# A change to a kernel

A Trainium2 kernel in raw Bass. Each change is traced through the code before it is run; then its result is given, and at the end why.

## The inputs

The reference program's inputs, by name, type and shape:

~~~text
L0_attn_x: float32 [8, 1024, 256]
L0_attn_W_in: float32 [256, 512]
L0_attn_b_in: float32 [512]
L0_attn_conv_w: float32 [256, 1, 4]
L0_attn_conv_b: float32 [256]
L0_attn_W_bc: float32 [256, 32]
L0_attn_b_bc: float32 [32]
L0_attn_W_dt: float32 [256, 256]
L0_attn_b_dt: float32 [256]
L0_attn_A_log: float32 [256, 16]
L0_attn_D: float32 [256]
L0_attn_W_out: float32 [256, 256]
L0_attn_b_out: float32 [256]
L0_attn_ln_g: float32 [256]
L0_attn_ln_b: float32 [256]
L0_ffn_gate_w: float32 [256, 8]
L0_ffn_w1: float32 [8, 256, 512]
L0_ffn_b1: float32 [8, 512]
L0_ffn_ln1_g: float32 [8, 512]
L0_ffn_ln1_b: float32 [8, 512]
L0_ffn_w2: float32 [8, 512, 256]
L0_ffn_b2: float32 [8, 256]
L0_ffn_ln_g: float32 [256]
L0_ffn_ln_b: float32 [256]
~~~

## The kernel

This version passes the check below. Parts that the changes do not touch are left out, as marked.

~~~python
import numpy as np
import concourse.bass as bass
from concourse import mybir
from contextlib import ExitStack, contextmanager
ALU = mybir.AluOpType
ACT = mybir.ActivationFunctionType
AX = mybir.AxisListType
F32 = mybir.dt.float32
BF16 = mybir.dt.bfloat16
I32 = mybir.dt.int32
BATCH, SEQ, DIM, STATE, TAPS = 8, 1024, 256, 16, 4
EXPERTS, HIDDEN = 8, 512
P = 128
EPS = 1e-5
KD = DIM // P
KH = HIDDEN // P
TOKENS = BATCH * SEQ
TILES = TOKENS // P
CHUNK = 512
TPC = CHUNK // P
CHUNKS = TOKENS // CHUNK
# ... lines 22 to 29 stand in the diff
BLOCKS = EXPERTS * REGION + IDLE_BLOCKS
GROUP = 8
TURNS = TILES // GROUP
PARTS = 3
BC = 2 * STATE
TASKS = ["ssm0", "ssm1", "gate0", "bc", "dt0", "dt1", "gate1", None]
CONV_TURN = TASKS.index("ssm1") + 1
# ... lines 37 to 43 stand in the diff
    def mark(self, ins):
        ins.then_inc(self.sem, 1)
        self.n += 1
    def wait(self):
        self.eng.wait_ge(self.sem, self.base + self.n)
# ... lines 49 to 55 left out
def build_program(nc, x, W_in, b_in, conv_w, conv_b, W_bc, b_bc, W_dt, b_dt, A_log, D_skip, W_out, b_out,
                  ln_g, ln_b, gate_w, w1, b1, ln1_g, ln1_b, w2, b2, fln_g, fln_b, out):
    x = x.rearrange("b t d -> (b t) d")
# ... lines 59 to 65 stand in the diff
    b2_parts_d = nc.dram_tensor("b2_parts_d", [PARTS, EXPERTS * DIM], BF16).ap()
    ctx = ExitStack()
    with ctx:
        def sb(name, shape, dt=F32):
            return ctx.enter_context(nc.sbuf_tensor(name, shape, dt))
# ... lines 71 to 75 left out
        w2_sb = sb("w2_sb", [P, EXPERTS, KH, DIM])
# ... lines 77 to 79 left out
        b2_rows = sb("b2_rows", [PARTS, EXPERTS, DIM], BF16)
# ... lines 81 to 85 left out
        b_in_sb = sb("b_in_sb", [P, 2 * KD])
        conv_w_sb = sb("conv_w_sb", [P, KD, TAPS])
        conv_b_sb = sb("conv_b_sb", [P, KD])
        b_dt_sb = sb("b_dt_sb", [P, KD])
        b_bc_sb = sb("b_bc_sb", [PARTS * BC, 1])
        A_sb = sb("A_sb", [P, KD, STATE])
        D_sb = sb("D_sb", [P, KD])
        diagD = sb("diagD", [P, KD, P])
        ident = sb("ident", [P, P])
        before = sb("before", [P, P])
        ones = sb("ones", [P, P])
        ones_bf = sb("ones_bf", [PARTS, P], BF16)
        pick = sb("pick", [PARTS * BC, STATE, P], BF16)
        eps_col = sb("eps_col", [P, 1])
        half_neg = sb("half_neg", [P, 1])
# ... lines 101 to 103 left out
        b_out_rep = sb("b_out_rep", [P, DIM])
        weight = sb("weight", [P, TILES, 2])
        place = sb("place", [P, TILES, 2], I32)
# ... lines 107 to 113 stand in the diff
            def take(self, *shape):
                n = int(np.prod(shape))
                v = self.tensor[:, self.at:self.at + n]
                self.at += n
                assert self.at <= self.size, (self.at, self.size)
                if len(shape) == 2:
                    return v.rearrange("p (a b) -> p a b", a=shape[0])
                if len(shape) == 3:
                    return v.rearrange("p (a b c) -> p a b c", a=shape[0], b=shape[1])
                return v
# ... lines 124 to 127 left out
        x_conv = scan_area.take(KD, CHUNK)
        dtx = scan_area.take(KD, CHUNK)
        gate_silu = [scan_area.take(KD, CHUNK)]
        dt_sb = [scan_area.take(KD, CHUNK)]
# ... lines 132 to 136 left out
        h_sb = scan_area.take(4, KD, CHUNK)
        scan_more = Carve(sb("more", [P, 7300]), 7300)
        B_rep = [scan_more.take(2, CHUNK) for _ in range(2)]
        xpad = scan_more.take(KD, TAPS - 1 + CHUNK)
        mid = scan_more.take(KD, CHUNK)
        gated = scan_more.take(KD, CHUNK)
        bc_f = scan_more.take(CHUNK)[0:PARTS * BC, :]
        bc_rest = scan_more.take(CHUNK)[0:PARTS * BC, :]
# ... lines 145 to 150 stand in the diff
        e_g0, e_g1, e_b0, e_b1 = (more_again.take(DIM) for _ in range(4))
        estats = [more_again.take(2, 2, 6) for _ in range(END_BUFS)]
# ... lines 153 to 162 left out
        expert_f, block_f = early.take(LOADED), early.take(LOADED)
# ... lines 164 to 172 left out
        result_row, region_shift, place_step = (results.take(TILES, 2) for _ in range(3))
        h_last = sb("h_last", [P, KD, STATE])
# ... lines 175 to 187 stand in the diff
        psY = pb("psY", [P, KD * CHUNK])
        psC = pb("psC", [P, 2 * CHUNK])
        psB = pb("psB", [P, CHUNK])
        psH = pb("psH", [P, HIDDEN])
        psT = pb("psT", [P, HIDDEN])
        psX = pb("psX", [P, HIDDEN])
        psTr = [psH, psT]
        names = """gate_zero w_small w_mamba w_ffn w_end biases_in pads_found pad_fill b_split b_split_out b_rows_in consts_pool zeros_ready
# ... lines 196 to 204 stand in the diff
        S = {n: sem(n) for n in names}
        block = ctx.enter_context(nc.Block())
# ... lines 207 to 216 left out
        for dst, src, n in ((b_in_sb, b_in, 2 * KD), (conv_b_sb, conv_b, KD), (b_dt_sb, b_dt, KD), (D_sb, D_skip, KD)):
# ... lines 218 to 233 left out
        def _(sp):
# ... lines 235 to 280 left out
            def store_tile(u):
                sp.wait_ge(S["y_copied"], u + 1)
                sp.dma_start(sorted_y[bass.ds(u * P, P), :], y_out[:, :]).then_inc(S["y_stored"], 16)
# ... lines 284 to 309 left out
            with sp.Fori(0, BATCH) as b:
                for half in range(2):
                    for pr in range(PAIRS):
# ... lines 313 to 321 left out
                        if pr == TASKS.index("gate1"):
                            sp.wait_ge(S["gate_ready"], 2 * c + 4)
                            load_chunk(c + 2)
            store_mamba(CHUNKS)
# ... lines 326 to 331 stand in the diff
            sp.wait_ge(S["exp_done"], CHUNKS * STATE + 2)
            sp.wait_ge(S["dbx_done"], CHUNKS * STATE + 2 + 2)
            for dst, src in end_loads:
                sp.dma_start(dst, src).then_inc(S["w_end"], 16)
# ... lines 336 to 355 left out
        def _(pool):
# ... lines 357 to 363 left out
            pool.affine_select(out=before[:, :], in_=before[:, :], compare_op=ALU.is_gt, fill=0.0, base=0,
                               pattern=[[1, P]], channel_multiplier=-1).then_inc(S["pool_consts"], 1)
            for r in range(PARTS):
                pool.wait_ge(S["pool_consts"], 5 + r)
                pool.affine_select(out=pick[:, :, :], in_=pick[:, :, :], compare_op=ALU.not_equal, fill=1.0,
                                   base=-(BC * r + STATE), pattern=[[-1, STATE], [0, P]], channel_multiplier=1
                                   ).then_inc(S["pool_consts"], 1)
            pool.memset(ones[:, :], 1.0).then_inc(S["pool_consts"], 1)
# ... lines 372 to 382 stand in the diff
            pool.wait_ge(S["pool_consts"], CONSTS - 1)
            pool.memset(not_first[:, :, 0:1], 0.0).then_inc(S["pool_consts"], 1)
# ... lines 385 to 392 left out
            pool.sem_inc(S["dbx_done"], 2)
            pool.wait_ge(S["scattered"], 16 * 2 * (TILES - FIRST))
            pool.memset(gate_silu[1], 0.0).then_inc(S["gate_zero"], 1)
            pool.memset(h_sb[:, 2:4], 0.0).then_inc(S["gate_zero"], 1)
            def inflow_of(s, n, k, g, chunk):
                par = n // 2 % 2
                pool.wait_ge(S[f"B_loaded{par}"], 16 * (chunk * (PAIRS // 2) + n // 4 + 1))
                pool.wait_ge(S["scan_done"], s + 2 - k)
                if n == 0:
# ... lines 402 to 412 stand in the diff
                for half in range(2):
                    for pr in range(PAIRS):
                        c = b * 2 + half
# ... lines 416 to 426 stand in the diff
            pool.wait_ge(S["dbx_done"], CHUNKS * STATE + 2 + 2)
            pool.wait_ge(S["w_end"], 16 * len(end_loads))
            pool.tensor_tensor(e_b0, e_b0, e_b1, ALU.add).then_inc(S["e_bias"], 1)
# ... lines 430 to 447 left out
        def _(act):
# ... lines 449 to 457 left out
            def exp_of(j):
                act.wait_ge(S["scores_ready"], j + 1)
                nc.scalar.activation(probs, scratch, ACT.Exp).then_inc(S["exp_ready"], 1)
# ... lines 461 to 480 left out
            with act.Fori(0, TURNS - 1) as j:
                root_of(j + 1)
                exp_of(j)
                copy_T(j + 1)
                keep(j + 1)
            exp_of(TURNS - 1)
            act.wait_ge(S["w_small"], W_SMALL)
            nc.scalar.activation(A_sb[:, :, :], A_sb[:, :, :], ACT.Exp).then_inc(S["A_exp"], 1)
            act.wait_ge(S["A_exp"], 1)
            nc.scalar.activation(A_sb[:, :, :], A_sb[:, :, :], ACT.Copy, scale=-1.0).then_inc(S["A_exp"], 1)
            act.wait_ge(S["A_exp"], 2)
            act.sem_inc(S["gelu_done"], 1)
            def decay_of(s, n, k, g, par):
                if n == 0:
                    act.wait_ge(S["dtx_ready"], g + 1)
                act.wait_ge(S["scan_done"], s + 1)
                for hd in range(KD):
                    e = nc.scalar.activation(decay[:, k, hd], dt_sb[par][:, hd], ACT.Exp, scale=A_sb[:, hd, n:n + 1])
# ... lines 499 to 527 stand in the diff
            def soft_exp(g):
                act.wait_ge(S["soft_taken"], 2 * g + 2)
                nc.scalar.activation(mid, mid, ACT.Exp, scale=-1.0).then_inc(S["soft_exp"], 1)
# ... lines 531 to 539 stand in the diff
            act.sem_inc(S["gate_done"], 1)
# ... lines 541 to 543 left out
            with act.Fori(0, BATCH) as b:
                for half in range(2):
                    for pr in range(PAIRS):
                        c = b * 2 + half
                        u = c * PAIRS + pr
                        s = c * STATE + pr * 2
                        g, ahead = c + 1, 1 - half
# ... lines 551 to 575 stand in the diff
                for t in range(2):
                    at = bass.ds((k * END_BUFS + off) * 2 + t, 1)
                    a = nc.scalar.activation(exn[q][:, t, :], ex[q][:, t, :], ACT.Identity, scale=rstd[:, at], bias=shift[:, at])
# ... lines 579 to 583 left out
            def normalise_sums(k, off):
                q = off % END_BUFS
                act.wait_ge(S["e_scale"], k * END_BUFS + off + 1)
                for t in range(2):
                    for l, v in enumerate((er0, er1)):
                        a = nc.scalar.activation(v[q][:, t, :], v[q][:, t, :], ACT.Identity,
                                                 scale=ers[q][:, t, l:l + 1], bias=enm[q][:, t, l:l + 1])
# ... lines 591 to 600 left out
            for p in range(PAIRS_E - END_BUFS, PAIRS_E):
# ... lines 602 to 604 left out
                    normalise_x(0, p + 2)
# ... lines 606 to 612 stand in the diff
            def logits_of(j, q):
# ... lines 614 to 644 left out
            with pe.Fori(0, TURNS - 1) as j:
                transposes(j + 1, True)
            pe.wait_ge(S["w_mamba"], W_MAMBA)
# ... lines 648 to 664 stand in the diff
                for k in range(KD):
                    nc.tensor.matmul(psH[:, :], ffn_xT[:, k, :], w1_sb[:, bass.ds(e, 1), k, :].rearrange("p o h -> p (o h)"),
# ... lines 667 to 679 stand in the diff
                    pe.wait_ge(S["bcp_ready"], g + 1)
# ... lines 681 to 697 stand in the diff
                m.then_inc(S[done], 1)
            def task(name, g):
                hd = int(name[-1]) if name[-1].isdigit() else 0
# ... lines 701 to 712 left out
                sem_of, count = {"ssm0": ("xpad_ready", 2 * g + 1), "ssm1": ("xpad_ready", 2 * g + 2),
                                 "gate0": ("gate_raw", 2 * g + 1), "gate1": ("gate_raw", 2 * g + 2),
                                 "bc": ("bc_taken", g + 1),
                                 "dt0": ("soft_taken", 2 * g + 1), "dt1": ("soft_taken", 2 * g + 2)}[name]
                pe.wait_ge(S[sem_of], count)
            def project_out(c):
                pe.wait_ge(S["y_gated"], c + 1)
                for q in range(TPC):
                    for k in range(KD):
                        m = nc.tensor.matmul(psY[:, q * DIM:(q + 1) * DIM], gated[:, k, q * P:(q + 1) * P], W_out_sb[:, k, :],
                                             start=(k == 0), stop=(k == KD - 1))
                m.then_inc(S["out_ready"], 1)
            order = ["ssm0", "ssm1", "gate0", "gate1", "bc", "dt0", "dt1"]
            for at, name in enumerate(order):
# ... lines 727 to 729 left out
                if name == "bc":
# ... lines 731 to 743 stand in the diff
                        c = b * 2 + half
                        u = c * PAIRS + pr
                        s = c * STATE + pr * 2
# ... lines 747 to 778 stand in the diff
            chain = Chain(dve, S["dve_chain"])
            one = lambda v, shape: v.to_broadcast(shape)
            def hold():
                V.memset(held[:, :], 0.0)
# ... lines 783 to 792 left out
            def step(ins):
                chain.mark(ins)
                chain.wait()
# ... lines 796 to 889 left out
            def keep_last(u, n):
                buf = 2 * (n // 2 % 2)
                dve.wait_ge(S["scan_done"], 2 * u + 2 + 2)
                chain.mark(V.tensor_copy(h_last[:, :, n:n + 2].rearrange("p h n -> p n h"), h_sb[:, buf:buf + 2, :, CHUNK - 1]))
            def times_C(u, n, k, half):
                s = 2 * u + k
                h = h_sb[:, 2 * (n // 2 % 2) + k]
                dve.wait_ge(S["scan_done"], s + 2 + 1)
                if half == 0 and k == 0:
                    chain.wait()
                dve.wait_ge(S["repC_ready"], s + 1)
                V.tensor_tensor(h, h, psC[:, k * CHUNK:(k + 1) * CHUNK].rearrange("p (a t) -> p a t", a=1)
                                .to_broadcast([P, KD, CHUNK]), ALU.mult).then_inc(S["hC_done"], 1)
            def hidden_stats(u):
# ... lines 904 to 914 stand in the diff
                if zero:
# ... lines 916 to 938 stand in the diff
                V.tensor_tensor(mo_stage[:, :].rearrange("p (q d) -> p q d", q=TPC), psY[:, :].rearrange("p (q d) -> p q d", q=TPC),
                                b_out_rep[:, :].rearrange("p (q d) -> p q d", q=1).to_broadcast([P, TPC, DIM]), ALU.add
                                ).then_inc(S["mo_copied"], 1)
            def convolve(g, hd):
                dve.wait_ge(S["xpad_ready"], 2 * g + hd + 1)
                for t in range(TAPS):
                    src, w = xpad[:, hd, t:t + CHUNK], conv_w_sb[:, hd, t:t + 1]
                    if t == 0:
                        a = V.tensor_scalar(mid[:, hd], src, w, conv_b_sb[:, hd:hd + 1], ALU.mult, ALU.add)
                    else:
                        chain.wait()
                        a = V.scalar_tensor_tensor(mid[:, hd], src, w, mid[:, hd], ALU.mult, ALU.add)
                    if t == TAPS - 1 and hd == KD - 1:
# ... lines 952 to 968 stand in the diff
                chain.wait()
# ... lines 970 to 976 stand in the diff
            dve.wait_ge(S["w_small"], W_SMALL)
            for hd in range(KD):
# ... lines 979 to 993 stand in the diff
            step(V.tensor_tensor(row_base[:, :], row_next[:, :], row_base[:, :], ALU.subtract))
# ... lines 995 to 1001 left out
            step(V.tensor_tensor(slot_cmp[0:1], slots[0:1, :].rearrange("p (t o) -> p t o", o=1).to_broadcast(shape),
# ... lines 1003 to 1015 stand in the diff
            chain.wait()
            chain.mark(V.tensor_scalar(region_shift, result_row, float(REGION * P), None, ALU.is_ge))
            chain.wait()
            chain.mark(V.tensor_scalar(region_shift, region_shift, skipped[:, 0:1], None, ALU.mult))
            chain.wait()
# ... lines 1021 to 1028 left out
            chain.wait()
            chain.mark(V.tensor_scalar(result_row, result_row, float(LAG * P), None, ALU.add))
            chain.wait()
            V.tensor_copy(place_y[:, :, :], result_row).then_inc(S["results_placed"], 1)
            dve.wait_ge(S["results_placed"], 1)
# ... lines 1034 to 1040 stand in the diff
                        for pr in range(PAIRS):
                            c = b * 2 + half
                            u = c * PAIRS + pr
                            g, ahead = c + 1, 1 - half
                            scan_of(u, pr * 2, 0, half)
# ... lines 1046 to 1076 stand in the diff
            two = lambda v: v.rearrange("p (o d) -> p o d", o=1).to_broadcast([P, 2, DIM])
# ... lines 1078 to 1144 left out
        args.append(nc.dram_tensor(name, a.shape, _mybir.dt.from_np(a.dtype), kind="ExternalInput").ap())
# ... lines 1146 to 1149 left out
~~~

## The check

Each version is built for the chip and then run in the instruction-level simulator with its race detector on. The run must end, and the outputs must be finite and agree with the reference within bounds. A version can fail by a data race, a semaphore race, a deadlock, NaN or inf, wrong values, a read of memory that it has not written, or a refusal by the build. The simulator fills memory that was never written with NaN and refuses most reads of bytes that still belong to an earlier tile.

## Change 1, to the kernel above

~~~diff
--- before.py
+++ after.py
@@ -22,8 +22,9 @@
 PAIRS = STATE // 2
 SORTED = 2 * TILES + EXPERTS
 LAG = 2
+AHEAD = 1
 REGION = TILES + 1
-FFN_TURNS = SORTED + LAG
+FFN_TURNS = SORTED
 MAMBA_TURNS = CHUNKS * PAIRS
 LOADED = FFN_TURNS + 2
 IDLE_BLOCKS = LOADED - 2 * TILES
@@ -37,7 +38,7 @@
 GATE_TURN = 3
 DT_TAKEN = TASKS.index("dt1") + 1
 END_BUFS = 4
-CONSTS = 23
+CONSTS = 22
 class Chain:
     def __init__(self, eng, sem):
         self.eng, self.sem, self.base, self.n = eng, sem, 0, 0
@@ -59,7 +60,7 @@
     out = out.rearrange("b t d -> (b t) d")
     xnT_d = nc.dram_tensor("xnT_d", [CHUNKS + 2, P, KD * CHUNK], F32).ap()
     sorted_x = nc.dram_tensor("sorted_x", [BLOCKS * P, DIM], F32).ap()
-    sorted_y = nc.dram_tensor("sorted_y", [FFN_TURNS * P, DIM], F32).ap()
+    sorted_y = nc.dram_tensor("sorted_y", [(FFN_TURNS + LAG) * P, DIM], F32).ap()
     mamba_d = nc.dram_tensor("mamba_d", [TOKENS + CHUNK, DIM], F32).ap()
     B_rows_d = nc.dram_tensor("B_rows_d", [CHUNKS + 1, STATE, CHUNK], F32).ap()
     b1_parts_d = nc.dram_tensor("b1_parts_d", [PARTS, EXPERTS * HIDDEN], BF16).ap()
@@ -107,7 +108,7 @@
         place_y = sb("place_y", [P, TILES, 2], I32)
         pad_row = sb("pad_row", [1, EXPERTS], I32)
         row_of = sb("row_of", [1, LOADED], I32)
-        expert_of = sb("expert_of", [1, LOADED + LAG], I32)
+        expert_of = sb("expert_of", [1, LOADED + AHEAD], I32)
         class Carve:
             def __init__(self, tensor, size):
                 self.tensor, self.size, self.at = tensor, size, 0
@@ -145,6 +146,7 @@
         bc_parts = [scan_more.take(CHUNK // 2)[0:PARTS * BC, :].bitcast(BF16) for _ in range(2)]
         bc_mid = scan_more.take(CHUNK // 2)[0:PARTS * BC, :].bitcast(BF16)
         mo_stage = sb("mo_stage", [P, KD * CHUNK])
+        y_sb = sb("y_sb", [P, TPC, DIM])
         end_area = Carve(area, TILES * DIM)
         ex, emo, ey1, ey2, exn, er0, er1, eo = ([end_area.take(2, DIM) for _ in range(END_BUFS)] for _ in range(8))
         more_again = Carve(scan_more.tensor, 7300)
@@ -175,13 +177,13 @@
         xin = sb("xin", [P, DIM])
         ffn_xT = sb("ffn_xT", [P, KD, P])
         h_norm = sb("h_norm", [P, HIDDEN])
-        h_T = sb("h_T", [P, KH, P])
+        h_T = sb("h_T", [P, 2, KH, P])
         y_out = sb("y_out", [P, DIM])
         stats = sb("stats", [P, GROUP, 6])
         turn_mv = sb("turn_mv", [P, GROUP, 2])
         hstats = sb("hstats", [P, 6])
         hmv = sb("hmv", [P, 2])
-        hve = sb("hve", [P, 1])
+        hln = sb("hln", [P, 1])
         held = sb("held", [P, 1])
         hrs = sb("hrs", [P, 1])
         tiles_of, tiles_end, skipped = (sb(f"te{i}", [P, EXPERTS]) for i in range(3))
@@ -196,9 +198,9 @@
             zero_fill x_in ve_ready sqrt_ready xn_ready tr_ready T_copied logits_done xT_store0 xT_store1
             scores_ready exp_ready chosen_ready counts_ready logits_taken placed xn_kept tables_ready results_placed scattered_first scattered dve_chain A_exp diag_ready
             xT_loaded ssm_ready gate_ready xpad_free xpad_ready gate_raw gate_done conv_ready xc_ready bc_ready
-            bc_taken dt_ready bcp_ready soft_taken soft_exp soft_ready dtx_ready seed_done B_stored B_loaded0 B_loaded1 repC_ready
-            exp_done dbx_done scan_done hC_done sum_done y_gated out_ready mo_copied mo_stored
-            xin_loaded xin_T xT_copied h_ready bn_done var_ready ve_h rstd_ready norm_done hT_done gelu_done
+            bc_taken bc_rest_ready bc_mid_ready dt_ready bcp_ready soft_taken soft_exp soft_ready dtx_ready seed_done B_stored B_loaded0 B_loaded1 repC_ready
+            exp_done dbx_done scan_done hC_done sum_done y_taken yT_ready y_gated out_ready mo_copied mo_stored
+            xin_loaded xin_T xT_copied h_ready bn_done var_ready hln_ready rstd_ready norm_done hT_done gelu_done
             y_ready y_copied y_stored pool_consts
             e_bias e_xb e_mamba exn_ready e_chain e_var e_sqrt e_scale e_norm""".split()
         names += [f"{n}{q}" for n in ("ex_in", "ey_in", "e_done", "e_store") for q in range(END_BUFS)]
@@ -326,6 +328,8 @@
             with sp.Fori(MAMBA_TURNS, FFN_TURNS) as u:
                 load_tile(u + 2)
                 store_tile(u)
+            for u in range(FFN_TURNS, FFN_TURNS + LAG):
+                store_tile(u)
             sp.wait_ge(S["xin_loaded"], 16 * LOADED)
             sp.wait_ge(S["xT_loaded"], 16 * (CHUNKS + 2))
             sp.wait_ge(S["mo_stored"], 16 * (CHUNKS + 1) + 16)
@@ -372,11 +376,10 @@
             pool.memset(ones_bf[:, :], 1.0).then_inc(S["pool_consts"], 1)
             pool.memset(eps_col[:, :], EPS).then_inc(S["pool_consts"], 1)
             pool.memset(half_neg[:, :], -0.5).then_inc(S["pool_consts"], 1)
-            pool.memset(h_norm[:, :], 0.0).then_inc(S["pool_consts"], 1)
-            pool.memset(h_T[:, :, :], 0.0).then_inc(S["pool_consts"], 1)
+            pool.memset(h_T[:, :, :, :], 0.0).then_inc(S["pool_consts"], 1)
             pool.memset(ones_e, 1.0).then_inc(S["pool_consts"], 1)
             pool.memset(not_first, 1.0).then_inc(S["pool_consts"], 1)
-            pool.memset(expert_of[:, 0:LAG], 0).then_inc(S["pool_consts"], 1)
+            pool.memset(expert_of[:, 0:AHEAD], 0).then_inc(S["pool_consts"], 1)
             for v, step in ((iota_e[:, :], 1), (iota_tile[:, :], P), (slots, 1), (row_next, REGION * P), (row_base, REGION * P)):
                 pool.iota(v, pattern=[[step, v.shape[1]]], base=0, channel_multiplier=0,
                           allow_small_or_imprecise_dtypes=True).then_inc(S["pool_consts"], 1)
@@ -402,11 +405,6 @@
                     pool.wait_ge(S["dtx_ready"], g + 1)
                 pool.tensor_tensor(inflow[:, k], dtx, B_rep[par][:, k].rearrange("p (a t) -> p a t", a=1).to_broadcast([P, KD, CHUNK]),
                                    ALU.mult).then_inc(S["dbx_done"], 1)
-            def rstd_of(u):
-                pool.wait_ge(S["var_ready"], u + 1)
-                pool.tensor_tensor(hve[:, :], hmv[:, 1:2], eps_col[:, :], ALU.add).then_inc(S["ve_h"], 1)
-                pool.wait_ge(S["ve_h"], u + 1)
-                pool.tensor_tensor(hrs[:, :], hve[:, :], half_neg[:, :], ALU.pow).then_inc(S["rstd_ready"], 1)
             for k in range(2):
                 inflow_of(k, k, k, 0, 0)
             with pool.Fori(0, BATCH) as b:
@@ -416,11 +414,8 @@
                         s = c * STATE + pr * 2
                         chunk = c + (pr + 1) // PAIRS
                         inflow_of(s + 2, (pr * 2 + 2) % STATE, 0, c + 1, chunk)
-                        rstd_of(c * PAIRS + pr)
                         inflow_of(s + 3, (pr * 2 + 3) % STATE, 1, c + 1, chunk)
-            with pool.Fori(MAMBA_TURNS, FFN_TURNS) as u:
-                rstd_of(u)
-            pool.wait_ge(S["y_stored"], 16 * FFN_TURNS + 16)
+            pool.wait_ge(S["y_stored"], 16 * (FFN_TURNS + LAG) + 16)
             pool.wait_ge(S["mo_stored"], 16 * (CHUNKS + 1) + 16)
             pool.wait_ge(S["xT_loaded"], 16 * (CHUNKS + 2))
             pool.wait_ge(S["exp_done"], CHUNKS * STATE + 2)
@@ -499,29 +494,64 @@
                 e.then_inc(S["exp_done"], 1)
             def copy_xT(t):
                 act.wait_ge(S["xin_T"], t + 1)
+                act.wait_ge(S["h_ready"], t)
                 nc.scalar.activation(ffn_xT[:, :, :], psX[:, 0:KD * P].rearrange("p (k t) -> p k t", k=KD), ACT.Copy
                                      ).then_inc(S["xT_copied"], 1)
-            def copy_y(u, src=psX):
+            def copy_y(u):
                 act.wait_ge(S["y_ready"], u + 1)
                 act.wait_ge(S["y_stored"], u * 16 + 16)
-                nc.scalar.activation(y_out[:, :], src[:, 0:DIM], ACT.Copy).then_inc(S["y_copied"], 1)
-            def expert(u):
-                return act.value_load(expert_of[0:1, bass.ds(u - 1 + LAG, 1)], min_val=0, max_val=EXPERTS - 1)
-            def gelu(u, e):
-                act.wait_ge(S["y_ready"], u + 1)
+                nc.scalar.activation(y_out[:, :], psX[:, DIM:2 * DIM], ACT.Copy).then_inc(S["y_copied"], 1)
+            def expert(t):
+                return act.value_load(expert_of[0:1, bass.ds(t + AHEAD, 1)], min_val=0, max_val=EXPERTS - 1)
+            def hidden_root(u):
+                act.wait_ge(S["var_ready"], u + 1)
+                nc.scalar.activation(hln[:, :], hmv[:, 1:2], ACT.Ln, bias=eps_col[:, 0:1]).then_inc(S["hln_ready"], 1)
+                act.wait_ge(S["hln_ready"], u + 1)
+                nc.scalar.activation(hrs[:, :], hln[:, :], ACT.Exp, scale=-0.5).then_inc(S["rstd_ready"], 1)
+            def gelu(u, buf, e):
                 act.wait_ge(S["hT_done"], u + 1)
                 for k in range(KH):
-                    a = nc.scalar.activation(h_T[:, k, :], psT[:, k * P:(k + 1) * P], ACT.Gelu,
+                    a = nc.scalar.activation(h_T[:, buf, k, :], psT[:, k * P:(k + 1) * P], ACT.Gelu,
                                              scale=g1_T[:, bass.ds(e * KH + k, 1)], bias=be1_T[:, bass.ds(e * KH + k, 1)])
                 a.then_inc(S["gelu_done"], 1)
-            def take_dt(hd, g, par):
-                act.wait_ge(S["dt_ready"], 2 * g + hd + 1)
-                nc.scalar.activation(mid[:, hd], psB[:, :], ACT.Abs, bias=b_dt_sb[:, hd:hd + 1])
-                nc.scalar.activation(dt_sb[par][:, hd], psB[:, :], ACT.Relu, bias=b_dt_sb[:, hd:hd + 1]
-                                     ).then_inc(S["soft_taken"], 1)
+            def with_exp():
+                nc.scalar.preload_act_table_set("natural_log_exp_and_others")
+            def with_gelu():
+                nc.scalar.preload_act_table_set("gelu_and_others")
+            def take(name, g, par):
+                hd = int(name[-1]) if name[-1].isdigit() else 0
+                if name[:3] == "ssm":
+                    act.wait_ge(S["ssm_ready"], 2 * g + hd + 1)
+                    act.wait_ge(S["xpad_free"], g + 1)
+                    nc.scalar.activation(xpad[:, hd, TAPS - 1:], psB[:, :], ACT.Identity, bias=b_in_sb[:, hd:hd + 1]
+                                         ).then_inc(S["xpad_ready"], 1)
+                elif name[:4] == "gate":
+                    act.wait_ge(S["gate_ready"], 2 * g + hd + 1)
+                    nc.scalar.activation(gate_silu[par][:, hd], psB[:, :], ACT.Identity, bias=b_in_sb[:, KD + hd:KD + hd + 1]
+                                         ).then_inc(S["gate_raw"], 1)
+                elif name == "bc":
+                    if not isinstance(g, int):
+                        act.wait_ge(S["B_stored"], 16 * g)
+                    act.wait_ge(S["bc_ready"], g + 1)
+                    nc.scalar.activation(bc_f, psB[0:PARTS * BC, :], ACT.Identity, bias=b_bc_sb[:, 0:1])
+                    nc.scalar.activation(bc_parts[par], psB[0:PARTS * BC, :], ACT.Identity, bias=b_bc_sb[:, 0:1]
+                                         ).then_inc(S["bc_taken"], 1)
+                elif name[:2] == "dt":
+                    act.wait_ge(S["dt_ready"], 2 * g + hd + 1)
+                    nc.scalar.activation(mid[:, hd], psB[:, :], ACT.Abs, bias=b_dt_sb[:, hd:hd + 1])
+                    nc.scalar.activation(dt_sb[par][:, hd], psB[:, :], ACT.Relu, bias=b_dt_sb[:, hd:hd + 1]
+                                         ).then_inc(S["soft_taken"], 1)
+            def bc_middle(g, par):
+                act.wait_ge(S["bc_rest_ready"], g + 1)
+                nc.scalar.activation(bc_mid, bc_rest, ACT.Copy)
+                nc.scalar.activation(bc_parts[par][BC:2 * BC, :], bc_rest[BC:2 * BC, :], ACT.Copy).then_inc(S["bc_mid_ready"], 1)
             def conv_silu(g):
                 act.wait_ge(S["conv_ready"], g + 1)
                 nc.scalar.activation(x_conv, mid, ACT.Silu).then_inc(S["xc_ready"], 1)
+            def copy_sum(c):
+                act.wait_ge(S["sum_done"], c * PAIRS + 2)
+                nc.scalar.activation(y_sb[:, :, :], psY[:, :].rearrange("p (q d) -> p q d", q=TPC), ACT.Copy
+                                     ).then_inc(S["y_taken"], 1)
             def gate_silu_of(g, par):
                 act.wait_ge(S["gate_raw"], 2 * g + 2)
                 nc.scalar.activation(gate_silu[par], gate_silu[par], ACT.Silu).then_inc(S["gate_done"], 1)
@@ -531,9 +561,14 @@
             def soft_ln(g):
                 act.wait_ge(S["soft_exp"], g + 1)
                 nc.scalar.activation(mid, mid, ACT.Ln, bias=1.0).then_inc(S["soft_ready"], 1)
+            for name in ("ssm0", "ssm1", "gate0", "gate1"):
+                take(name, 0, 0)
             conv_silu(0)
-            take_dt(0, 0, 0)
-            take_dt(1, 0, 0)
+            with_exp()
+            take("bc", 0, 0)
+            bc_middle(0, 0)
+            take("dt0", 0, 0)
+            take("dt1", 0, 0)
             soft_exp(0)
             soft_ln(0)
             act.wait_ge(S["gate_zero"], 2)
@@ -551,25 +586,41 @@
                         state = [(pr * 2 + 2 + k) % STATE for k in range(2)]
                         par = half if pr < PAIRS - 1 else ahead
                         e = expert(u)
-                        if TASKS[pr - 1] in ("dt0", "dt1"):
-                            take_dt(int(TASKS[pr - 1][-1]), g, ahead)
+                        if pr == 0:
+                            copy_sum(c)
+                        if pr > 0 and TASKS[pr - 1] is not None:
+                            take(TASKS[pr - 1], g, ahead)
                         decay_of(s + 2, state[0], 0, g, par)
-                        copy_y(u)
                         decay_of(s + 3, state[1], 1, g, par)
+                        hidden_root(u)
                         copy_xT(u + 1)
+                        if pr == TASKS.index("bc") + 1:
+                            bc_middle(g, ahead)
                         if pr == DT_TAKEN:
                             soft_exp(g)
                             soft_ln(g)
-                        gelu(u, e)
+                        with_gelu()
+                        copy_y(u)
+                        gelu(u, pr % 2, e)
                         if pr == CONV_TURN:
                             act.wait_ge(S["seed_done"], g + 1)
                             conv_silu(g)
                         if pr == GATE_TURN:
                             gate_silu_of(c, half)
-            with act.Fori(MAMBA_TURNS, FFN_TURNS) as u:
-                copy_xT(u + 1)
-                copy_y(u, psC)
-                gelu(u, expert(u))
+                        with_exp()
+            copy_sum(CHUNKS)
+            with act.Fori(0, (FFN_TURNS - MAMBA_TURNS) // 2) as j:
+                for k in range(2):
+                    u = MAMBA_TURNS + j * 2 + k
+                    e = expert(u)
+                    copy_xT(u + 1)
+                    hidden_root(u)
+                    with_gelu()
+                    copy_y(u)
+                    gelu(u, k, e)
+                    with_exp()
+            for u in range(FFN_TURNS, FFN_TURNS + LAG):
+                copy_y(u)
             def normalise_x(k, off):
                 q, n = off % END_BUFS, k + off // END_BUFS
                 act.wait_ge(S[f"ex_in{q}"], 32 * (n + 1))
@@ -606,7 +657,7 @@
                 normalise_sums(0, p)
         @block.tensor
         def _(pe):
-            for name, ahead in (("tr_ready", 1), ("sum_done", 1)):
+            for name, ahead in (("tr_ready", 1), ("sum_done", 2)):
                 pe.sem_inc(S[name], ahead)
             pe.wait_ge(S["pool_consts"], CONSTS)
             pe.wait_ge(S["w_small"], W_SMALL)
@@ -648,17 +699,19 @@
             pe.wait_ge(S["diag_ready"], KD)
             def transpose_x(t):
                 pe.wait_ge(S["xin_loaded"], 16 * (t + 1))
+                if not (isinstance(t, int) and t == 0):
+                    pe.wait_ge(S["xT_copied"], t)
                 for k in range(KD):
                     m = nc.tensor.transpose(psX[:, k * P:(k + 1) * P], xin[:, k * P:(k + 1) * P], ident[:, :])
                 m.then_inc(S["xin_T"], 1)
             def transpose_h(u):
-                pe.wait_ge(S["norm_done"], u + 1)
+                pe.wait_ge(S["norm_done"], u + 1 + 1)
                 pe.wait_ge(S["gelu_done"], u + 1)
                 for k in range(KH):
                     m = nc.tensor.transpose(psT[:, k * P:(k + 1) * P], h_norm[:, k * P:(k + 1) * P], ident[:, :])
                 m.then_inc(S["hT_done"], 1)
             def expert(t):
-                return pe.value_load(expert_of[0:1, bass.ds(t + LAG, 1)], min_val=0, max_val=EXPERTS - 1)
+                return pe.value_load(expert_of[0:1, bass.ds(t + AHEAD, 1)], min_val=0, max_val=EXPERTS - 1)
             def up(t, e):
                 pe.wait_ge(S["xT_copied"], t + 1)
                 pe.wait_ge(S["norm_done"], t + 1)
@@ -667,13 +720,13 @@
                                      start=(k == 0), stop=False)
                 nc.tensor.matmul(psH[:, :], ones_bf[:, :], b1_rows[:, bass.ds(e, 1), :].rearrange("p o h -> p (o h)"),
                                  start=False, stop=True).then_inc(S["h_ready"], 1)
-            def down(u, e, dst=psX):
-                pe.wait_ge(S["xT_copied"], u + 1)
-                pe.wait_ge(S["gelu_done"], u + 1)
+            def down(u, buf, e):
+                pe.wait_ge(S["y_copied"], u + 1 + 1)
+                pe.wait_ge(S["gelu_done"], u + 1 + 1)
                 for k in range(KH):
-                    nc.tensor.matmul(dst[:, 0:DIM], h_T[:, k, :], w2_sb[:, bass.ds(e, 1), k, :].rearrange("p o d -> p (o d)"),
+                    nc.tensor.matmul(psX[:, DIM:2 * DIM], h_T[:, buf, k, :], w2_sb[:, bass.ds(e, 1), k, :].rearrange("p o d -> p (o d)"),
                                      start=(k == 0), stop=False)
-                nc.tensor.matmul(dst[:, 0:DIM], ones_bf[:, :], b2_rows[:, bass.ds(e, 1), :].rearrange("p o d -> p (o d)"),
+                nc.tensor.matmul(psX[:, DIM:2 * DIM], ones_bf[:, :], b2_rows[:, bass.ds(e, 1), :].rearrange("p o d -> p (o d)"),
                                  start=False, stop=True).then_inc(S["y_ready"], 1)
             def spread_C(s, n, k, par, g):
                 if n == 0:
@@ -681,17 +734,31 @@
                 pe.wait_ge(S["hC_done"], s + 1)
                 nc.tensor.matmul(psC[:, k * CHUNK:(k + 1) * CHUNK], pick[:, n, :], bc_parts[par],
                                  start=True, stop=True).then_inc(S["repC_ready"], 1)
-            def add_up(u, before):
-                pe.wait_ge(S["hC_done"], 2 * u + 2)
+            def add_up(u, buf):
                 for k in range(2):
+                    pe.wait_ge(S["hC_done"], 2 * u + k + 1 + 2)
                     for hd in range(KD):
-                        m = nc.tensor.matmul(psY[:, hd * CHUNK:(hd + 1) * CHUNK], ident[:, :], h_sb[:, 2 * before + k, hd],
-                                             start=False, stop=True, skip_group_check=True)
+                        for q in range(TPC):
+                            m = nc.tensor.matmul(psY[:, q * DIM + hd * P:q * DIM + (hd + 1) * P],
+                                                 h_sb[:, 2 * buf + k, hd, q * P:(q + 1) * P], ident[:, :],
+                                                 is_transpose=True, start=False, stop=True, skip_group_check=True)
                 m.then_inc(S["sum_done"], 1)
-            def seed():
+            def seed(c):
+                if c is not None:
+                    pe.wait_ge(S["mo_copied"], c + 1)
+                for q in range(TPC):
+                    for hd in range(KD):
+                        m = nc.tensor.matmul(psY[:, q * DIM + hd * P:q * DIM + (hd + 1) * P], x_conv[:, hd, q * P:(q + 1) * P],
+                                             diagD[:, hd, :], start=(q * DIM % CHUNK == 0 and hd == 0), stop=True,
+                                             skip_group_check=True)
+                m.then_inc(S["seed_done"], 1)
+            def transpose_sum(c):
+                pe.wait_ge(S["y_taken"], c + 1)
                 for hd in range(KD):
-                    m = nc.tensor.matmul(psY[:, hd * CHUNK:(hd + 1) * CHUNK], diagD[:, hd, :], x_conv[:, hd], start=True, stop=True)
-                m.then_inc(S["seed_done"], 1)
+                    for q in range(TPC):
+                        m = nc.tensor.transpose(psY[:, hd * CHUNK + q * P:hd * CHUNK + (q + 1) * P],
+                                                y_sb[:, q, hd * P:(hd + 1) * P], ident[:, :])
+                m.then_inc(S["yT_ready"], 1)
             def project(dst, weights, src, done):
                 for k in range(KD):
                     m = nc.tensor.matmul(dst, weights[k], src[:, k], start=(k == 0), stop=(k == KD - 1))
@@ -731,13 +798,19 @@
                     ranks(TURNS - 1)
             wait_taken("dt1", 0)
             pe.wait_ge(S["tables_ready"], 1)
-            seed()
-            spread_C(0, 0, 0, 0, 0)
+            seed(None)
+            for k in range(2):
+                spread_C(k, k, k, 0, 0)
             transpose_x(0)
+            for k in range(KD):
+                m = nc.tensor.transpose(psX[:, DIM + k * P:DIM + (k + 1) * P], xin[:, k * P:(k + 1) * P], ident[:, :])
+            m.then_inc(S["y_ready"], 1)
             pe.wait_ge(S["w_ffn"], W_FFN)
             pe.wait_ge(S["b_rows_in"], 32)
             up(0, expert(0))
+            transpose_x(1)
             pe.wait_ge(S["gate_zero"], 2)
+            transpose_sum(0)
             with pe.Fori(0, BATCH) as b:
                 for half in range(2):
                     for pr in range(PAIRS):
@@ -747,32 +820,39 @@
                         g, ahead = c + 1, 1 - half
                         state = [(pr * 2 + 2 + k) % STATE for k in range(2)]
                         par = half if pr < PAIRS - 1 else ahead
-                        e_down, e_up = expert(u - LAG), expert(u + 1)
-                        down(u, e_down)
+                        e_down, e_up = expert(u - 1), expert(u + 1)
                         transpose_h(u)
-                        spread_C(s + 1, pr * 2 + 1, 1, half, g)
-                        pe.wait_ge(S["y_copied"], u + 1)
-                        transpose_x(u + 1)
-                        if pr == 1:
-                            pe.wait_ge(S["mo_copied"], c + 1)
-                            seed()
-                        add_up(u, 1 - pr % 2)
-                        spread_C(s + 2, state[0], 0, par, g)
+                        up(u + 1, e_up)
+                        if pr == 0:
+                            for k in range(2):
+                                spread_C(s + 2 + k, state[k], k, par, g)
+                            project_out(c)
+                        if pr == PAIRS - 1:
+                            add_up(u, pr % 2)
                         if TASKS[pr] is not None:
                             wait_taken(TASKS[pr - 1] if pr else "gate1", g if pr else c)
                             task(TASKS[pr], g)
                         if pr == 0:
-                            project_out(c)
-                        up(u + 1, e_up)
-            add_up(MAMBA_TURNS, 1)
+                            seed(c)
+                        else:
+                            for k in range(2):
+                                spread_C(s + 2 + k, state[k], k, par, g)
+                        transpose_x(u + 2)
+                        if pr == PAIRS - 1:
+                            transpose_sum(c + 1)
+                        down(u - 1, (pr + 1) % 2, e_down)
+                        if pr != PAIRS - 1:
+                            add_up(u, pr % 2)
             project_out(CHUNKS)
-            with pe.Fori(MAMBA_TURNS, FFN_TURNS) as u:
-                e_down, e_up = expert(u - LAG), expert(u + 1)
-                transpose_x(u + 1)
-                transpose_h(u)
-                pe.wait_ge(S["y_copied"], u)
-                down(u, e_down, dst=psC)
-                up(u + 1, e_up)
+            with pe.Fori(0, (FFN_TURNS - MAMBA_TURNS) // 2) as j:
+                for k in range(2):
+                    u = MAMBA_TURNS + j * 2 + k
+                    e_down, e_up = expert(u - 1), expert(u + 1)
+                    transpose_h(u)
+                    up(u + 1, e_up)
+                    down(u - 1, 1 - k, e_down)
+                    transpose_x(u + 2)
+            down(FFN_TURNS - 1, 1, expert(FFN_TURNS - 1))
         @block.vector
         def _(dve):
             V = nc.vector
@@ -904,11 +984,12 @@
                 dve.wait_ge(S["h_ready"], u + 1)
                 V.bn_stats(hstats[:, :], psH[:, :]).then_inc(S["bn_done"], 1)
                 dve.wait_ge(S["bn_done"], u + 1)
-            def hidden_aggregate():
+                hold()
                 V.bn_aggr(hmv[:, :], hstats[:, :]).then_inc(S["var_ready"], 1)
             def hidden_norm(u):
                 dve.wait_ge(S["rstd_ready"], u + 1)
-                dve.wait_ge(S["hT_done"], u + 1)
+                if not (isinstance(u, int) and u == 0):
+                    dve.wait_ge(S["hT_done"], u)
                 V.tensor_scalar(h_norm[:, :], psH[:, :], hmv[:, 0:1], hrs[:, 0:1], ALU.subtract, ALU.mult
                                 ).then_inc(S["norm_done"], 1)
             def pad_left(zero):
@@ -916,23 +997,6 @@
                     V.memset(xpad[:, :, 0:TAPS - 1], 0.0).then_inc(S["xpad_free"], 1)
                 else:
                     V.tensor_copy(xpad[:, :, 0:TAPS - 1], xpad[:, :, CHUNK:]).then_inc(S["xpad_free"], 1)
-            def take(name, g, par):
-                if name in ("ssm0", "ssm1"):
-                    hd = int(name[-1])
-                    dve.wait_ge(S["ssm_ready"], 2 * g + hd + 1)
-                    dve.wait_ge(S["xpad_free"], g + 1)
-                    V.tensor_scalar(xpad[:, hd, TAPS - 1:], psB[:, :], b_in_sb[:, hd:hd + 1], None, ALU.add
-                                    ).then_inc(S["xpad_ready"], 1)
-                elif name in ("gate0", "gate1"):
-                    hd = int(name[-1])
-                    dve.wait_ge(S["gate_ready"], 2 * g + hd + 1)
-                    V.tensor_scalar(gate_silu[par][:, hd], psB[:, :], b_in_sb[:, KD + hd:KD + hd + 1], None, ALU.add
-                                    ).then_inc(S["gate_raw"], 1)
-                elif name == "bc":
-                    if not isinstance(g, int):
-                        dve.wait_ge(S["B_stored"], 16 * g)
-                    dve.wait_ge(S["bc_ready"], g + 1)
-                    V.tensor_scalar(bc_f, psB[0:PARTS * BC, :], b_bc_sb[:, 0:1], None, ALU.add).then_inc(S["bc_taken"], 1)
             def copy_mo(c):
                 dve.wait_ge(S["out_ready"], c + 1)
                 dve.wait_ge(S["mo_stored"], c * 16 + 16)
@@ -952,17 +1016,14 @@
                         a.then_inc(S["conv_ready"], 1)
                     else:
                         chain.mark(a)
-            def split_bc(g, par):
-                parts = bc_parts[par]
+            def bc_residue(g, par):
                 dve.wait_ge(S["bc_taken"], g + 1)
-                chain.mark(V.tensor_copy(parts, bc_f))
-                chain.wait()
-                chain.mark(V.tensor_tensor(bc_rest, bc_f, parts, ALU.subtract))
-                chain.wait()
-                chain.mark(V.tensor_copy(bc_mid, bc_rest))
-                chain.wait()
-                chain.mark(V.tensor_copy(parts[BC:2 * BC, :], bc_mid[BC:2 * BC, :]))
-                V.tensor_tensor(parts[2 * BC:, :], bc_rest[2 * BC:, :], bc_mid[2 * BC:, :], ALU.subtract).then_inc(S["bcp_ready"], 1)
+                V.tensor_tensor(bc_rest, bc_f, bc_parts[par], ALU.subtract).then_inc(S["bc_rest_ready"], 1)
+            def bc_lowest(g, par):
+                dve.wait_ge(S["bc_rest_ready"], g + 1)
+                dve.wait_ge(S["bc_mid_ready"], g + 1)
+                V.tensor_tensor(bc_parts[par][2 * BC:, :], bc_rest[2 * BC:, :], bc_mid[2 * BC:, :], ALU.subtract
+                                ).then_inc(S["bcp_ready"], 1)
             def finish_dt(g, par):
                 dve.wait_ge(S["soft_ready"], g + 1)
                 chain.mark(V.tensor_tensor(dt_sb[par], dt_sb[par], mid, ALU.add))
@@ -970,7 +1031,7 @@
                 dve.wait_ge(S["dbx_done"], g * STATE + 2)
                 V.tensor_tensor(dtx, dt_sb[par], x_conv, ALU.mult).then_inc(S["dtx_ready"], 1)
             def gate(c, par):
-                dve.wait_ge(S["sum_done"], c * PAIRS + 2)
+                dve.wait_ge(S["yT_ready"], c + 1)
                 dve.wait_ge(S["gate_done"], c + 1)
                 V.tensor_tensor(gated, psY[:, :].rearrange("p (a t) -> p a t", a=KD), gate_silu[par], ALU.mult
                                 ).then_inc(S["y_gated"], 1)
@@ -979,15 +1040,10 @@
                 V.tensor_scalar(diagD[:, hd, :], ident[:, :], D_sb[:, hd:hd + 1], None, ALU.mult).then_inc(S["diag_ready"], 1)
             dve.wait_ge(S["scattered_first"], 16 * 2 * FIRST)
             pad_left(True)
-            for name in ("ssm0", "ssm1"):
-                take(name, 0, 0)
             for hd in range(KD):
                 convolve(0, hd)
             scores(TURNS - 1)
-            take("gate0", 0, 0)
-            take("gate1", 0, 0)
             choices(TURNS - 1)
-            take("bc", 0, 0)
             places(TURNS - 1)
             step(V.scalar_tensor_tensor(shift[:, :], mean_var[:, :, 0], -1.0, rstd[:, :], ALU.mult, ALU.mult))
             V.tensor_copy(pad_row[:, :], row_next[0:1, :]).then_inc(S["pads_found"], 1)
@@ -1003,13 +1059,14 @@
                                  along(tiles_end), ALU.is_ge))
             step(V.tensor_reduce(expert_f[0:1, :], slot_cmp[0:1], AX.X, ALU.add))
             step(V.tensor_scalar(expert_f[0:1, :], expert_f[0:1, :], float(EXPERTS - 1), None, ALU.min))
-            step(V.tensor_copy(expert_of[:, LAG:], expert_f[0:1, :]))
+            step(V.tensor_copy(expert_of[:, AHEAD:], expert_f[0:1, :]))
             step(V.tensor_tensor(slot_cmp[0:1], slot_cmp[0:1], along(skipped), ALU.mult))
             step(V.tensor_reduce(block_f[0:1, :], slot_cmp[0:1], AX.X, ALU.add))
             step(V.tensor_tensor(block_f[0:1, :], block_f[0:1, :], slots[0:1, :], ALU.add))
             step(V.tensor_scalar(block_f[0:1, :], block_f[0:1, :], float(P), None, ALU.mult))
             V.tensor_copy(row_of[:, :], block_f[0:1, :]).then_inc(S["tables_ready"], 1)
-            split_bc(0, 0)
+            bc_residue(0, 0)
+            bc_lowest(0, 0)
             chain.mark(V.tensor_scalar(skipped[:, :], skipped[:, :], float(P), None, ALU.mult))
             chain.wait()
             chain.mark(V.tensor_copy(result_row, place[:, :, :]))
@@ -1034,7 +1091,7 @@
             finish_dt(0, 0)
             dve.wait_ge(S["seed_done"], 1)
             dve.wait_ge(S["scattered"], 16 * 2 * (TILES - FIRST))
-            PER_CHUNK = KD * TAPS - 1 + 4 + 1
+            PER_CHUNK = KD * TAPS - 1 + 1
             with dve.Fori(0, BATCH) as b:
                 with chain.turn(b, BATCH, 2 * PER_CHUNK + PAIRS):
                     for half in range(2):
@@ -1046,31 +1103,27 @@
                             scan_of(u, pr * 2 + 1, 1, half)
                             if half == 0:
                                 keep_last(u, pr * 2)
-                            if pr > 0 and TASKS[pr - 1] is not None:
-                                take(TASKS[pr - 1], g, ahead)
                             hidden_stats(u)
                             if pr == 1:
                                 copy_mo(c)
+                            if pr == TASKS.index("bc") + 1:
+                                bc_residue(g, ahead)
                             times_C(u, pr * 2, 0, half)
+                            times_C(u, pr * 2 + 1, 1, half)
+                            hidden_norm(u)
                             if pr == 0:
+                                gate(c, ahead)
                                 pad_left(ahead == 0)
                             if pr in (CONV_TURN - 1, CONV_TURN):
                                 convolve(g, pr - CONV_TURN + 1)
-                            hidden_aggregate()
-                            times_C(u, pr * 2 + 1, 1, half)
-                            if pr == 0:
-                                gate(c, ahead)
-                            hidden_norm(u)
                             if pr == TASKS.index("bc") + 1:
-                                split_bc(g, ahead)
+                                bc_lowest(g, ahead)
                             if pr == DT_TAKEN:
                                 finish_dt(g, ahead)
             gate(CHUNKS, 1)
             copy_mo(CHUNKS)
             with dve.Fori(MAMBA_TURNS, FFN_TURNS) as u:
                 hidden_stats(u)
-                hold()
-                hidden_aggregate()
                 hidden_norm(u)
             dve.wait_ge(S["w_end"], 16 * len(end_loads))
             e_chain = Chain(dve, S["e_chain"])
~~~

### Trace

1. Diff inventory, in order.
- Constants: `AHEAD = 1`, `FFN_TURNS` 138 to 136, `CONSTS` 22. `sorted_y` keeps 138 tiles; `expert_of` becomes `LOADED + AHEAD`.
- Buffers: `y_sb` is new (4 KiB), `h_T` now has two buffers (+2 KiB), `hve` becomes `hln`. New semaphores are `bc_rest_ready`, `bc_mid_ready`, `y_taken`, `yT_ready`, `hln_ready`.
- SP: two extra `store_tile` calls.
- Pool: the `h_norm` memset and `rstd_of` go.
- ACT: gains all `take`s, `hidden_root`, `bc_middle`, `copy_sum` and table preloads; y is read from `psX[:, DIM:2*DIM]`.
- PE: `down` writes `psX[:, DIM:2*DIM]`, `transpose_x` runs two tiles ahead, `add_up` and `seed` write psY token-major, `transpose_sum` is new.
- DVE: `take`s leave, `split_bc` splits in two, `hidden_norm` and `gate` move.

2. Counts. LOADED = 138, MAMBA_TURNS = 128, and the tail has 8 turns, 4 trips of 2. `transpose_x(u + 2)` ends at tile 137, so 138 loads, which matches LOADED. CONSTS falls by one for the removed `h_norm` memset. `PER_CHUNK`: `split_bc` had four `chain.mark`s and now has none, giving 7 + 1. Both agree.

3. Expert table. `expert(t)` reads index t + 1. `down(-1)` reads index 0, covered by `memset(expert_of[:, 0:AHEAD], 0)`. The largest index is 137, inside 139 entries. In bounds.

4. y pipeline counts. The prelude gives `y_ready` = 1; `down(-1)` through `down(135)` add 137, total 138. `copy_y(137)` wants 138. `down(135)` wants `y_copied` 137, given by `copy_y(136)`, which wants `y_ready` 137 from `down(134)`. No hang there.

5. `h_T`. `gelu(u, pr % 2)` writes the buffer `down(u-2)` read. It waits `hT_done` u+1, and `transpose_h(u)` follows `down(u-2)` on PE, whose matmuls complete in program order. `down(u-1)` waits `gelu_done` u+1, that is gelu(u-1), with the ACT initial increment. Closed.

6. psH and h_norm. `transpose_h(u)` waits `norm_done` u+2. `up` with t = 0 already waited for 1, so an initial increment must stand in an omitted line; hidden_norm(u) then gives u+2. `hidden_norm(u)` waits `hT_done` u, the previous transpose. Consistent.

7. psY. `seed(c)` starts only at q = 0 and q = 2 with hd = 0, once per 2 KiB bank; the other regions find cleared bits and overwrite. Later `add_up` has `start=False`. Can an fp32 transpose accumulate? The Trainium skill's PSUM page limits "never accumulates" to 1- and 2-byte elements and says an fp32 transpose sets its bits, so no fault is shown. `sum_done` starts at 2: turn u-2's sum brings u+1 in both versions, so an unseen wait in `scan_of` keeps its meaning.

8. Deadlock around the chunk edge. At pr = 7 PE stops in `transpose_sum(c+1)` for `y_taken` c+2, from `copy_sum(c+1)` in ACT's next turn. ACT's turn u needs `y_ready` u+1 (down(u-2)) and `hT_done` u+1, both issued before the stop. At pr = 0 `seed(c)` waits `mo_copied` c+1 from DVE at pr = 1, which needs `up(u+1)` and `project_out(c)`, both already issued. No cycle in the printed lines.

9. The bc split. ACT writes `bc_f` and the bf16 parts, DVE writes `bc_rest` after `bc_taken`, ACT `bc_mid` after `bc_rest_ready`, DVE the lowest part after both. Slices start at partitions 32 and 64. Ordered.

10. Prelude use of xin. `transpose_x(0)` ends with `m.then_inc(S["xin_T"], 1)`. Then two more transposes read `xin[:, k * P:(k + 1) * P]` into `psX[:, DIM + k * P:...]` and only increment `y_ready`. Does anything hold the load of tile 1 until they finish? There is one `xin` buffer. `load_tile` is omitted, so its wait is unseen; a wait for `xin_T` would leave these reads unprotected. That remains a suspicion.

11. The same place in PSUM, with printed lines. `copy_xT` waits `xin_T` t+1 and `h_ready` t. For t = 0 that is 1 and 0, so wherever ACT calls it, it may read psX columns 0..255 while the extra transposes write columns 256..511. psX is 512 fp32, exactly one 2 KiB bank. The PSUM page says a TensorE write and a ScalarE read of one bank and quadrant at once collide even at disjoint columns.

12. Steady state, turn u = 10 (pr = 2). ACT: `copy_xT(11)` takes `xT_copied` to 12, then `with_gelu()`, then `copy_y(10)` reads psX columns 256..511 after `y_ready` 11, which down(8) gave in turn 9. PE: `up(11)` waits `xT_copied` 12, a task and spreads follow, then `transpose_x(12)` waits `xT_copied` 12 and writes columns 0..255. The wait on `y_copied` 11 stands in `down(9)`, after that transpose. Could another wait order them? `wait_taken("ssm1")` is met by `take` at the start of ACT's turn 10. `spread_C` waits `hC_done`, from DVE work that needs decays, not `copy_y(10)`. `xin_loaded` 13 comes from a load issued before `store_tile(10)` in the printed tail order; the mamba-loop order is omitted. Nothing printed orders copy_y(u) with transpose_x(u+2). The removed line `pe.wait_ge(S["y_copied"], u + 1)` before `transpose_x(u + 1)` had done so.

13. The converse pair. After `transpose_x(12)` gives `xin_T` 13, `copy_xT(12)` in ACT's turn 11 needs that and `h_ready` 12, already given by up(11). `down(9)` is still to write columns 256..511. `copy_xT` has no wait on `y_ready` for that write; `hidden_root(11)` depends on bn work, not on down(9). Another unordered same-bank pair.

14. Tail loop. There `down(u - 1)` precedes `transpose_x(u + 2)`, so its `y_copied` u+1 wait covers copy_y(u). The tail closes that pair; the mamba loop does not.

15. Weighing. Counts, table indices, double buffers and chunk handshakes hold. The joint use of bank psX by PE writes and ACT reads is left unordered from the prelude on and in the mamba turns, and the extra prelude read of xin may race with its reload. Disjoint columns do not help where the bank is the unit. The forecast is a reported data race (PSUM bank conflict or xin); the remaining doubt is whether the detector reports pairs that timing keeps apart.

Verdict before the run: it fails with a data race (chance of passing: 30 in 100).

### Result

The version deadlocked.

~~~text
DeadlockException: Deadlock detected!
simulate(): machine quiescent with 20 timeline(s) still parked — deadlock:
  core 0 I-120: parked on SemWait { wait: SyncWait { sync_type: semaphore, id: 106, ant_name: Some("pads_found"), wait_mode: sem_ge_imm, wait_value: Some(1), wait_reg: None }, receive_overhead_ns: 0 }
  core 0 I-1530: parked on SemWait { wait: SyncWait { sync_type: semaphore, id: 128, ant_name: Some("placed"), wait_mode: sem_ge_imm, wait_value: Some(8), wait_reg: None }, receive_overhead_ns: 8 }
  core 0 I-2502: parked on SemWait { wait: SyncWait { sync_type: semaphore, id: 123, ant_name: Some("scores_ready"), wait_mode: sem_ge_imm, wait_value: Some(8), wait_reg: None }, receive_overhead_ns: 8 }
  core 0 I-4395: parked on SemWait { wait: SyncWait { sync_type: semaphore, id: 141, ant_name: Some("xpad_ready"), wait_mode: sem_ge_imm, wait_value: Some(1), wait_reg: None }, receive_overhead_ns: 12 }
  core 0 I-7390: parked on SemWait { wait: SyncWait { sync_type: semaphore, id: 141, ant_name: Some("xpad_ready"), wait_mode: sem_ge_imm, wait_value: Some(1), wait_reg: None }, receive_overhead_ns: 7 }
[cut]
~~~

## Trying a fix

The message, cut after the fifth wait, shows "scores_ready" 8 and "xpad_ready" 1. TILES is 64, so TURNS is 8, and `exp_of(TURNS - 1)` on ACT waits for count 8. DVE supplies it in `scores(TURNS - 1)`, behind `convolve(0, hd)`, whose first wait is "xpad_ready" 1. The change moved `take("ssm0", 0, 0)`, the source of that count, to ACT behind `exp_of(TURNS - 1)`. So ACT and DVE wait for each other; the PE wait for "xpad_ready" and, likely, those for "placed" and "pads_found" follow. A repair must issue both ssm takes before the last exponential. Delaying that exponential restores the old order, takes, convolution, scores, exponential; moving `scores` forward would rest on the left-out place of its logits. No other printed take shows this cycle.

~~~diff
--- before.py
+++ after.py
@@ -479,5 +479,4 @@
                 copy_T(j + 1)
                 keep(j + 1)
-            exp_of(TURNS - 1)
             act.wait_ge(S["w_small"], W_SMALL)
             nc.scalar.activation(A_sb[:, :, :], A_sb[:, :, :], ACT.Exp).then_inc(S["A_exp"], 1)
@@ -562,5 +561,8 @@
                 act.wait_ge(S["soft_exp"], g + 1)
                 nc.scalar.activation(mid, mid, ACT.Ln, bias=1.0).then_inc(S["soft_ready"], 1)
-            for name in ("ssm0", "ssm1", "gate0", "gate1"):
+            for name in ("ssm0", "ssm1"):
+                take(name, 0, 0)
+            exp_of(TURNS - 1)
+            for name in ("gate0", "gate1"):
                 take(name, 0, 0)
             conv_silu(0)
~~~

ACT can now fill `xpad` while DVE stands in `convolve`, DVE then reaches `scores(TURNS - 1)`, and the exponential follows before the gate takes. No semaphore count changes, and `A_sb` does not depend on the moved call. The remaining risk is what the early deadlock hid: the second prelude read of `xin` after `xin_T` was raised, and the shared bank of `psX`. Those make a race about as likely as a pass. Chance of passing: 56 in 100.

The patched version failed with a data race.

~~~text
PsumBankConflict: PSUM bank conflict (core 0): Activation READ(psX) and the earlier PE WRITE(psX) both use PSUM bank 7, partitions 0-31, and nothing orders them: the earlier instruction is PE instruction #300 and engine Activation is only synchronized with PE instructions through #298. Two engines may not access one 2048-byte PSUM bank within the same 32-partition quadrant at the same time, reads included and whether or not their bytes overlap (here partitions 0-127 on PE and 0-127 on Activation): the bank is one single-ported RAM per partition and the hardware does not arbitrate. On trn2 the NEFF runs to completion and NRT reports TRAINIUM_NC_ERROR_TYPE_PSUM_COLLISION (NRT_EXEC_COMPLETED_WITH_ERR, code 1004), a colliding read can return corrupted data and a colliding Activation or DVE write is mostly dropped; measured for every pairing of a PE write, an Activation read or write and a DVE read or write in one block, clean across quadrants and across banks. Order the two with a semaphore wait, or put them on different banks. (neuron-cc's scheduler fences such pairs, in a pass concours
~~~

### A second try, on top of the first

The first fault is gone; the one it hid shows, cut at its end: step 11's pair on `psX`. Likely PE instructions through #298 end `transpose_x(0)`, and #300 is the last extra transpose, after "xin_T" was raised. Steps 12 and 13 name the same slip in the mamba turns. Step 14 holds except at the end: `copy_y(136)` waits for "y_ready" 137 from `down(134)`, yet `transpose_x(137)` follows that write unordered. The eight banks are all taken, so order must serve. The extra transposes go before `transpose_x(0)`, which also covers step 10's reads of `xin`; `copy_xT(t)` waits for "y_ready" t, which `down(t - 3)` gives; `transpose_x(t)` waits for "y_copied" t - 1; and the tail runs `transpose_x` before `down`.

~~~diff
--- before.py
+++ after.py
@@ -495,4 +495,6 @@
                 act.wait_ge(S["xin_T"], t + 1)
                 act.wait_ge(S["h_ready"], t)
+                if not (isinstance(t, int) and t == 0):
+                    act.wait_ge(S["y_ready"], t)
                 nc.scalar.activation(ffn_xT[:, :, :], psX[:, 0:KD * P].rearrange("p (k t) -> p k t", k=KD), ACT.Copy
                                      ).then_inc(S["xT_copied"], 1)
@@ -704,4 +706,5 @@
                 if not (isinstance(t, int) and t == 0):
                     pe.wait_ge(S["xT_copied"], t)
+                    pe.wait_ge(S["y_copied"], t - 1)
                 for k in range(KD):
                     m = nc.tensor.transpose(psX[:, k * P:(k + 1) * P], xin[:, k * P:(k + 1) * P], ident[:, :])
@@ -804,8 +807,9 @@
             for k in range(2):
                 spread_C(k, k, k, 0, 0)
-            transpose_x(0)
+            pe.wait_ge(S["xin_loaded"], 16)
             for k in range(KD):
                 m = nc.tensor.transpose(psX[:, DIM + k * P:DIM + (k + 1) * P], xin[:, k * P:(k + 1) * P], ident[:, :])
             m.then_inc(S["y_ready"], 1)
+            transpose_x(0)
             pe.wait_ge(S["w_ffn"], W_FFN)
             pe.wait_ge(S["b_rows_in"], 32)
@@ -853,6 +857,6 @@
                     transpose_h(u)
                     up(u + 1, e_up)
+                    transpose_x(u + 2)
                     down(u - 1, 1 - k, e_down)
-                    transpose_x(u + 2)
             down(FFN_TURNS - 1, 1, expert(FFN_TURNS - 1))
         @block.vector
~~~

In turn u both reads of `psX` now follow `down(u - 2)`, and both writes follow `copy_y(u)`. No cycle arises: `copy_y(u)` already needed "y_ready" u + 1, and `down(u - 1)` already needed "y_copied" u + 1; at the chunk edge `copy_sum` comes before the new ACT wait. No semaphore total changes. The risk is a further fault hidden so far, in the left-out load waits, or wrong sums from the accumulating transposes. Chance of passing: 73 in 100.

The patched version passed the check.

The passing run confirms that the wait cycle and the reported `psX` conflict are gone; the patched version was not run on a chip. The patch cures both, giving up overlap of reads and writes in that bank. No run tested the steady-state or tail hunk alone. "A repair must issue both ssm takes" is too strong: moving `scores` might also serve. "`down(t - 3)` gives" fails at t = 1, served by the prelude. "Covers step 10's reads" guesses at `load_tile`. "Step 14 holds except at the end" mixes two pairs: the pair that step 14 names, `copy_y(u)` with `transpose_x(u + 2)`, is closed in every tail turn, and `copy_y(136)` with `transpose_x(137)` is another.

## Why change 1 failed

Each stream meets its waits in written order: that rule, read from the code, decides the deadlock. Earlier, DVE ran the ssm takes itself, so ACT could wait harmlessly. A chip would likely hang too (not run); the Trainium skill's page on debugging hangs lists unsatisfiable semaphore waits. The second fault falls to step 11's bank rule; earlier, `down` waited for `xT_copied` and the next `transpose_x` for `y_copied`.

The trace in hindsight. No step ordered the preludes of ACT and DVE. Step 1 recorded "ACT: gains all `take`s", and step 15 then declared the chunk handshakes sound without looking at the prelude ones. Step 8 looked for a cycle only at the chunk edge. Listing the producer of `xpad_ready` 1 and everything ahead of it on ACT closes the loop, though the body of `scores` is left out.

Step 11 was right: once the deadlock was gone, the second run reported a conflict whose instruction numbers fit its pair. The pairs of steps 12 and 13 follow by the same rule unless a left-out wait orders them; for step 12 the order of `load_tile` and `store_tile` in the mamba loop is not printed. No run reported them separately. Step 14 is right about the pair that it names, but no step looked at the bank order at the last tile, where `copy_y(136)` had no order with `transpose_x(137)`.

Step 10 stays a suspicion, since `load_tile` is left out; in the patched version the extra reads of `xin` come before `xin_T` is raised. Forecasting the race as the first failure was wrong, because the deadlock comes earlier and keeps the run from reaching the conflict on `psX`.

To carry over. When an operation moves from one engine's stream to another's, list everything ahead of it in the new stream, prelude included. Check that none of those waits needs, directly or through other streams, work that comes only after the moved result. When two uses come to share a PSUM bank, order every access by one engine against every access by another to the same 32-partition quadrant of it, reads against reads included, in the first and last turns too.
